# Count-matrix products interleaved with the edge slots: how many PSUM sums are in flight, where they lie, and when VectorE takes them

A Trainium2 kernel in raw Bass, reviewed for correctness before it was run.

## The reference

~~~python
import numpy as np
import jax
import jax.numpy as jnp
def _softmax(x, axis=-1):
    return jax.nn.softmax(x, axis=axis)
def _gelu(x):
    return jax.nn.gelu(x, approximate=True)
def _silu(x):
    return jax.nn.silu(x)
def _sigmoid(x):
    return jax.nn.sigmoid(x)
def _layernorm(x, axis=-1, eps=1e-05):
    m = jnp.mean(x, axis=axis, keepdims=True)
    v = jnp.var(x, axis=axis, keepdims=True)
    return (x - m) / jnp.sqrt(v + eps)
def _scatter_add(tgt, idx, src, axis=0):
    return tgt.at[idx].add(src)
def _segment_sum(src, seg, n):
    return jax.ops.segment_sum(src, seg, n)
kernel_name = 'mk_gnn_preln_d2_gnn_r8_128614'
def setup_inputs(seed: int=0):
    np.random.seed(seed)
    _w = jnp.asarray
    def _rec_inputs():
        import jax
        import jax.numpy as jnp
        _gk = jax.random.key(seed)
        x = -0.0005121 + 1.001 * jax.random.normal(jax.random.fold_in(_gk, 1), (12500, 64), jnp.float32)
        src = jax.random.randint(jax.random.fold_in(_gk, 2), (400000,), 0, 12500, jnp.int32)
        dst = jax.random.randint(jax.random.fold_in(_gk, 3), (400000,), 0, 12500, jnp.int32)
        _o = jnp.argsort(dst, stable=True)
        src = src[_o]
        dst = dst[_o]
        edge_attr_16 = 0.000196303 + 1.00016 * jax.random.normal(jax.random.fold_in(_gk, 12), (400000, 16), jnp.float32)
        edge_type_16 = jax.random.randint(jax.random.fold_in(_gk, 14), (400000,), 0, 16, jnp.int32)
        return (x, src, dst, edge_attr_16, edge_type_16)
    x, src, dst, edge_attr_16, edge_type_16 = _rec_inputs()
    def _L0_gnn_setup():
        import jax, jax.numpy as jnp
        import numpy as np
        N_NODES = 6250
        N_EDGES = 100000
        D_IN = 64
        D_OUT = 64
        NUM_RELS = 16
        key = jax.random.key(seed)
        k1, k2, k3, k4, k5 = jax.random.split(key, 5)
        feat = jax.random.normal(k1, (N_NODES, D_IN), dtype=jnp.float32)
        weight = jax.random.normal(k2, (NUM_RELS, D_IN, D_OUT), dtype=jnp.float32) * 0.05
        src = jax.random.randint(k3, (N_EDGES,), 0, N_NODES, dtype=jnp.int32)
        dst = jax.random.randint(k4, (N_EDGES,), 0, N_NODES, dtype=jnp.int32)
        etypes = jax.random.randint(k5, (N_EDGES,), 0, NUM_RELS, dtype=jnp.int32)
        return {'feat': feat, 'weight': weight, 'src': src, 'dst': dst, 'etypes': etypes}
    _L0_gnn_all = _L0_gnn_setup()
    _L0_gnn_in = {k: v for k, v in _L0_gnn_all.items() if k in ('weight',)}
    del _L0_gnn_all
    def _L1_gnn_setup():
        import jax, jax.numpy as jnp
        import numpy as np
        N_NODES = 12500
        N_EDGES = 200000
        IN_CH = 64
        OUT_CH = 64
        EDGE_DIM = 16
        key = jax.random.key(seed)
        ks = jax.random.split(key, 8)
        x = jax.random.normal(ks[0], (N_NODES, IN_CH), dtype=jnp.float32)
        edge_index = jax.random.randint(ks[1], (2, N_EDGES), 0, N_NODES, dtype=jnp.int64)
        edge_attr = jax.random.normal(ks[2], (N_EDGES, EDGE_DIM), dtype=jnp.float32)
        W_l = jax.random.normal(ks[3], (IN_CH, OUT_CH), dtype=jnp.float32) / np.sqrt(IN_CH)
        b_l = jnp.zeros((OUT_CH,), dtype=jnp.float32)
        W_r = jax.random.normal(ks[4], (IN_CH, OUT_CH), dtype=jnp.float32) / np.sqrt(IN_CH)
        W_e = jax.random.normal(ks[5], (EDGE_DIM, OUT_CH), dtype=jnp.float32) / np.sqrt(EDGE_DIM)
        b_e = jax.random.normal(ks[6], (OUT_CH,), dtype=jnp.float32) * 0.01
        return {'x': x, 'edge_index': edge_index, 'edge_attr': edge_attr, 'W_l': W_l, 'b_l': b_l, 'W_r': W_r, 'W_e': W_e, 'b_e': b_e}
    _L1_gnn_all = _L1_gnn_setup()
    _L1_gnn_in = {k: v for k, v in _L1_gnn_all.items() if k in ('W_l', 'b_l', 'W_r', 'W_e', 'b_e')}
    del _L1_gnn_all
    return {'x': x, 'src': src, 'dst': dst, 'edge_attr_16': edge_attr_16, 'edge_type_16': edge_type_16, 'L0_gnn_weight': _L0_gnn_in['weight'], 'L1_gnn_W_l': _L1_gnn_in['W_l'], 'L1_gnn_b_l': _L1_gnn_in['b_l'], 'L1_gnn_W_r': _L1_gnn_in['W_r'], 'L1_gnn_W_e': _L1_gnn_in['W_e'], 'L1_gnn_b_e': _L1_gnn_in['b_e']}
def reference(x, src, dst, edge_attr_16, edge_type_16, L0_gnn_weight, L1_gnn_W_l, L1_gnn_b_l, L1_gnn_W_r, L1_gnn_W_e, L1_gnn_b_e):
    import jax
    import jax.numpy as jnp
    def _L0_gnn_ref(feat, weight, src, dst, etypes):
        import jax, jax.numpy as jnp
        import numpy as np
        N_NODES = 6250
        N_EDGES = 100000
        D_IN = 64
        D_OUT = 64
        NUM_RELS = 16
        num_rels = weight.shape[0]
        h_src = feat[src]
        msg = jnp.zeros((h_src.shape[0], weight.shape[2]), dtype=feat.dtype)
        for r in range(num_rels):
            mask = etypes == r
            msg = msg + h_src * mask[:, None].astype(feat.dtype) @ weight[r]
        out = jax.ops.segment_sum(msg, dst, num_segments=feat.shape[0])
        return out
    def _L1_gnn_ref(x, edge_index, edge_attr, W_l, b_l, W_r, W_e, b_e):
        import jax, jax.numpy as jnp
        import numpy as np
        N_NODES = 12500
        N_EDGES = 200000
        IN_CH = 64
        OUT_CH = 64
        EDGE_DIM = 16
        N = x.shape[0]
        row, col = (edge_index[0], edge_index[1])
        x_j = x[row]
        agg = jax.ops.segment_sum(x_j, col, num_segments=N)
        cnt = jax.ops.segment_sum(jnp.ones((row.shape[0],), x.dtype), col, num_segments=N)
        mean = agg / jnp.maximum(cnt, 1.0)[:, None]
        out = mean @ W_l + b_l + x @ W_r
        e = edge_attr @ W_e + b_e
        out = out + jnp.zeros_like(out).at[col].set(e)
        return out
    edge_index = jnp.stack([src, dst])
    h = jnp.maximum(_layernorm(x, axis=-1), 0.0)
    x = x + _L0_gnn_ref(h, L0_gnn_weight, src, dst, edge_type_16)
    h = jnp.maximum(_layernorm(x, axis=-1), 0.0)
    x = x + _L1_gnn_ref(h, edge_index, edge_attr_16, L1_gnn_W_l, L1_gnn_b_l, L1_gnn_W_r, L1_gnn_W_e, L1_gnn_b_e)
    return x
_drawn_inputs = setup_inputs
def setup_inputs(seed=0):
    import zlib
    import numpy as np
    out = dict(_drawn_inputs(seed))
    spreads = {'L1_gnn_b_l': (0.0, 0.1)}
    factors = {'L1_gnn_b_e': 8.0}
    for name, (base, spread) in spreads.items():
        noise = np.random.default_rng([zlib.crc32(name.encode()), seed]).standard_normal(out[name].shape)
        drawn = base * np.exp(spread * noise) if base else spread * noise
        out[name] = jnp.asarray(drawn.astype(out[name].dtype))
    for name, factor in factors.items():
        out[name] = (out[name] * factor).astype(out[name].dtype)
    return out
~~~

## The kernel before

This version passed the check below.

Parts that the change does not touch are left out, as marked.

~~~python
from contextlib import ExitStack
import concourse.bass as bass
from concourse import mybir
ALU = mybir.AluOpType
ACT = mybir.ActivationFunctionType
AX = mybir.AxisListType.X
F32 = mybir.dt.float32
I32 = mybir.dt.int32
U32 = mybir.dt.uint32
BF16 = mybir.dt.bfloat16
P = 128
G = 5
NG = 5
K = G * NG
WIN = 128
TB = 7
EPS = 1e-5
WD = 2
GRAIN = 16
WU = 2
WINS = 16
def gnn_two_layers(nc, x, src, dst, edge_attr, edge_type, w_rel, w_l, b_l, w_r, w_e, b_e, out):
    N, D = x.shape
    E = src.shape[0]
    R = w_rel.shape[0]
    A = edge_attr.shape[1]
    S = E // (P * K)
    NT = -(-N // P)
    NN = NT * P
    FULL = N // P
    PART = N - FULL * P
    WB = P // WD
    UB = WB // WU
    NP = NT // 2
    HW = NT * WD
    RUNS = E // GRAIN
    NODE_BITS = (N - 1).bit_length()
    MAXRUN = RUNS - P // GRAIN
    AHEAD = 3
    RUNS_AT, KEY_STEPS = 16, 9
    RING, UNIT_BANKS = WINS // WU, (2, 3, 4)
    SLOTS = S * NG
    UNITS = (NT + 2) * UB
    BANK_TILES = 4
    NB = NT // TB
    CNT = D
    M0 = D + 1 + A
    HALF = R * D // 2
    assert S * P * K == E and NB * TB == NT and NB % 2 == 0 and HALF == 512
    assert FULL == NT - 1 and S <= P and WIN == P and NT % 2 == 0 and WD == 2 and 2 * NODE_BITS < 32
    FP, FR = 125, RUNS // 125
    HC = 5
    assert FP * FR == RUNS and FR % (2 * HC) == 0
    HOLD = TB * P
    ROOM = HOLD + 3 * P
    DRIFT = P
    PER = N // S
    assert PER * S == N
    ready = [min(S, -(-(HOLD * (n + 1) + DRIFT) // PER)) for n in range(NB)]
    batch_of = [min(n for n in range(NB) if s < ready[n]) for s in range(S)]
    shift_at = [ready[n] * NG + 1 for n in range(NB)]
    def unit_slot(b, u):
        return ((b + 2) * UB + u) * SLOTS // UNITS
    units_at = [[(b, u) for b in range(-2, NT) for u in range(UB) if unit_slot(b, u) == c] for c in range(SLOTS)]
    full_at = [unit_slot(b, UB - 1) for b in range(NT)]
    turn_at = [unit_slot(2 * m - 1, UB - 1) - 1 for m in range(NP)]
    runs_at = [NG] + [unit_slot(2 * m - 2, RUNS_AT) for m in range(1, NP)]
    taken = set(turn_at) | {c + 1 for c in turn_at}
    mid_at = []
    for n in range(NB):
        def free_from(c, more):
            while any(c + i in taken for i in range(more + 1)):
                c += 1
            return c
        at = {"x1a": free_from(shift_at[n] + 1, 1)}
        at["x1b"] = free_from(at["x1a"] + 2, 1)
        at["sq"] = at["x1b"] + 2
        at["std"] = at["sq"] + 1
        at["norm"] = at["std"] + 1
        at["h"] = at["norm"] + 1
        at["hTa"] = free_from(at["h"] + 1, 1)
        at["hTb"] = free_from(at["hTa"] + 2, 1)
        at["pend"] = at["hTb"] + 2
        at["basea"] = free_from(at["hTb"] + 2, 2)
        at["baseb"] = free_from(at["basea"] + 3, 2)
        at["split"] = at["baseb"] + 3
        at["done"] = at["split"] + 2
        mid_at.append(at)
    bank_uses = sorted([(turn_at[m], "turn", m) for m in range(NP)]
                       + [(mid_at[n][k], k, n) for n in range(NB) for k in ("x1a", "x1b", "hTa", "hTb", "basea", "baseb")])
    bank_use = {(k, i): order for order, (c, k, i) in enumerate(bank_uses)}
    LAST = mid_at[NB - 1]["done"]
    early = [sum(mid_at[n]["done"] <= full_at[b] + 1 for n in range(NB)) for b in range(NT)]
    first_early = min(b for b in range(NT) if early[b])
    assert all(early[b] for b in range(first_early, NT)) and max(early) < NB
    EACH, MOST_TILES, ROOM_TILES, STORE_SLOTS, LOAD_SLOTS = 26, 28, TB, 4, 3
    ROOMS, ROOM_SB = 6, -(-ROOM_TILES * P // K)
    HEAD, HEAD_WHOLE = 5, 3
    done = [0] * NT
    mults = []
    mults_at = [[] for c in range(LAST)]
    early_mult = {}
    for c in range(LAST):
        left = EACH
        while left:
            if not mults or mults[-1]["at"] == mults[-1]["t1"]:
                if len(mults) >= 2 and mults[-2]["end"] + 2 > c:
                    break
                b = first_early + len(early_mult)
                if b < NT and c > full_at[b]:
                    mults.append({"b": b, "t0": 0, "at": 0, "t1": early[b] * TB, "early": True})
                    early_mult[b] = len(mults) - 1
                else:
                    known = sum(mid_at[n]["done"] <= c for n in range(NB)) * TB
                    least = 3 * TB if c < SLOTS - 65 else 2 * TB if c < SLOTS - 20 else TB
                    can = [b for b in range(HEAD_WHOLE, NT) if c >= full_at[b] + STORE_SLOTS + LOAD_SLOTS
                           and c > mid_at[b // TB]["split"] and (b < first_early or b in early_mult)
                           and known - done[b] >= least]
                    if not can or not ROOM_SB * NG + LOAD_SLOTS <= c < SLOTS - AHEAD - 2:
                        break
                    b = max(can, key=lambda b: (min(known - done[b], MOST_TILES), -b))
                    mults.append({"b": b, "t0": done[b], "at": done[b], "t1": min(known, done[b] + MOST_TILES),
                                  "early": False})
            m = mults[-1]
            n = min(left, m["t1"] - m["at"])
            mults_at[c].append((len(mults) - 1, m["at"], m["at"] + n))
            left -= n
            m["at"] += n
            if m["at"] == m["t1"]:
                m["end"] = c
                done[m["b"]] = m["t1"]
    for b, k in early_mult.items():
        assert full_at[b] < mults[k]["end"] <= full_at[b] + 6 and mults[k]["end"] + 1 < mid_at[b // TB]["pend"]
    late_mults = [k for k, m in enumerate(mults) if not m["early"]]
    late_pieces = [(k, t) for k in late_mults for t in range(mults[k]["t0"], mults[k]["t1"], ROOM_TILES)]
    late_piece = {piece: i for i, piece in enumerate(late_pieces)}
    late_load_at = [[] for c in range(SLOTS)]
    for c in range(LAST):
        for k, t0, t1 in mults_at[c]:
            for t in range(t0, t1):
                if (k, t) in late_piece:
                    late_load_at[c - LOAD_SLOTS].append(late_piece[k, t])
    PIECE = NT // 2
    LATE = (NB - 1) * TB
    cuts = [[c for c in (done[b], PIECE, LATE if b < HEAD else NT) if c >= done[b]] for b in range(NT)]
    pieces = [(b, t0, t1) for b in range(HEAD) for t0, t1 in zip(cuts[b], cuts[b][1:]) if t0 < t1]
    N_HEAD = len(pieces)
    pieces += [(b, LATE, NT) for b in range(HEAD)]
    pieces += [(b, t0, t1) for b in range(HEAD, NT) for t0, t1 in zip(cuts[b], cuts[b][1:]) if t0 < t1]
    last_piece = [max(i for i, piece in enumerate(pieces) if piece[0] == b) for b in range(NT)]
    PLACES, WORK_PLACES, TAIL_BANKS = 7, 3, (2, 3, 4, 0, 1)
    table0 = nc.dram_tensor("rel_table", (NN * R, D), F32, kind="Internal").ap()
    table1 = nc.dram_tensor("y_table", (NN, D), F32, kind="Internal").ap()
    ends = nc.dram_tensor("edge_ends", (E,), I32, kind="Internal").ap()
    runs = nc.dram_tensor("edge_runs", (RUNS, P), I32, kind="Internal").ap()
    counts = [nc.dram_tensor(f"counts{h}", (NT // 2 * P, NT * P), BF16, kind="Internal").ap() for h in range(2)]
    with ExitStack() as ctx:
        def sb(name, shape, dt=F32):
            return ctx.enter_context(nc.sbuf_tensor(name, shape, dt))
        def sem(name):
            return ctx.enter_context(nc.semaphore(name))
        SUMC = NN + WIN
        arena = sb("arena", [P, 2 * SUMC + 3 * NT * D // 2])
        sum0, sum1, work = arena[:, 0:SUMC], arena[:, SUMC:2 * SUMC], arena[:, 2 * SUMC:]
        x_sb = sb("x_sb", [P, NT, D])
        idx, rel, last = (work[:, i * S * K:(i + 1) * S * K].rearrange("p (s k) -> p s k", k=K) for i in range(3))
        idx = idx.bitcast(I32)
        packed = rel.bitcast(I32)
        y3 = work[:, :].bitcast(BF16).rearrange("p (t c) -> p t c", t=NT)
        msg = sb("msg", [P, K, M0])
# ... lines 171 to 193 left out
        WIN_F = (P + HW) // 2
        MID = 3 * TB * D
        IN_BATCH = 11
# ... lines 197 to 241 left out
        y3d = arena[:, o:o + NT * 3 * D // 2].bitcast(BF16).rearrange("p (t c) -> p t c", t=NT)
        pend = arena[:, o:o + NT * 3 * D // 2].rearrange("p (t c) -> p t c", t=NT)[:, :, 0:D]
        o += NT * 3 * D // 2
        IN_ARENA = WINS - IN_BATCH
        assert o + IN_ARENA * WIN_F <= 2 * SUMC
        wins = [arena[:, o + i * WIN_F:o + (i + 1) * WIN_F].bitcast(BF16) for i in range(IN_ARENA)]
        wins += [batch[:, MID + i * WIN_F:MID + (i + 1) * WIN_F].bitcast(BF16) for i in range(IN_BATCH)]
# ... lines 249 to 254 left out
        ps = ctx.enter_context(nc.psum_tensor("ps", [P, 8, 512], F32))
# ... lines 256 to 301 left out
        NSTEPS = 6
        NORM = ["sum", "cen", "sq", "var", "std", "rstd", "norm"]
        FA = family("table", NORM + ["hT", "relu", "rows", "actout", "dveout"])
        FB = family("mid", NORM + ["cols", "sumT", "x1", "cnt", "inv", "h", "hT", "back", "sign", "bias", "base",
                                   "y", "yhi", "xbase", "res1", "ymid", "ylow", "bank", "evicted", "mean", "pend"])
        FC = family("fin", ["cols1", "turned", "mean", "res"])
        FK = family("keys", ["staged", "own"])
        FU = family("unit", ["onehots", "done", "out"])
        FE = family("mult", ["done", "parts", "piece", "res"])
        roomed = [sem(f"roomed{q}") for q in range(ROOMS)]
        FT = family("tail", ["piece"])
# ... lines 313 to 317 left out
        LY = [family(f"ly{n}", ["free", "staged", "oh", "win", "acc", "attr", "attr_used"]) for n in range(2)]
# ... lines 319 to 324 left out
        MOST = S * -(-N // WIN)
# ... lines 326 to 355 left out
            return b // 2 * 16
        def added(s):
            return 1 + s + 2 * batch_of[s]
        def summed(n):
            return 1 + ready[n] + 2 * n
        def bank_free(eng, kind, i):
            if bank_use[kind, i] > 0:
                eng.wait_ge(FB["evicted"], bank_use[kind, i])
        def bank_full(eng, kind, i):
            eng.wait_ge(FB["bank"], bank_use[kind, i] + 1)
        def bank_evicted(eng, kind, i):
            eng.wait_ge(FB["evicted"], bank_use[kind, i] + 1)
        def has_pend(n):
            return (n + 1) * TB > first_early
        def pends(n):
            return sum(has_pend(i) for i in range(n + 1))
        def half_tiles(h):
            return (0, BANK_TILES) if h == "a" else (BANK_TILES, TB)
        def sum_cols(n, r0, r1, t0, t1):
            return sums2[n % 2][r0:r1, t0 * P:t1 * P]
        def bank_cols(r, t0, t1, c0, c1):
            return ps[0:r, 7, :].rearrange("p (t c) -> p t c", c=P)[:, 0:t1 - t0, c0:c1]
        def slots(v, s, g):
            return v[:, bass.ds(s, 1), g * G:g * G + G].rearrange("p s k -> p (s k)")
        def tiles(v, n):
            return v[:, bass.ds(n * TB, TB), :]
        def node_cols(v, r0, r1, n):
            return v[r0:r1, bass.ds(n * TB * P, TB * P)].rearrange("r (t p) -> r t p", p=P)
        def tile_cols(b, h, c):
            return ps[:, 4 * b + 2 * h:4 * b + 2 * h + 2, :].rearrange("p q c -> p (q c)")[:, 0:TB * P].rearrange(
                "p (t c) -> p t c", c=P)[:, :, 0:c]
        def spread(v):
            return v.unsqueeze(2).broadcast_to([P, TB, D])
        def unit_cols(b, u):
            q = UNIT_BANKS[(b * UB + u) % len(UNIT_BANKS)]
            return ps[:, q, :].rearrange("p (w c) -> p w c", w=WU)[:, :, 0:HW]
        def mult_bank(k):
            return ps[:, 5 + k % 2, 0:3 * D]
        def room_read(eng, i):
            k, t = late_pieces[i]
            if t + ROOM_TILES >= mults[k]["t1"]:
                eng.wait_ge(FE["done"], k + 1)
            else:
                eng.wait_ge(FE["piece"], i + 1 - sum(j < k for j in late_mults))
        def tail_bank(b):
            return ps[:, TAIL_BANKS[b % len(TAIL_BANKS)], 0:3 * D]
        def gather_group(pool, ly, got, table, t, g):
            pool.wait_ge(ly["staged"], t * NG + (g + 1))
            pool.nop(nofuse=True)
            for k in range(g * G, g * G + G):
                pool.indirect_dma_start(
                    msg[:, k, 0:D], None, table,
                    bass.IndirectOffsetOnAxis(ap=istage[:, k:k + 1].bitcast(U32), axis=0)).then_inc(got[g], 16)
        def product_group(pe, ly, got, rows, t, g, bank=0, attr_by_act=False):
            pe.wait_ge(got[g], (t + 1) * (16 * G))
            pe.wait_ge(ly["oh"], t * NG + (g + 1))
            if attr_by_act:
                pe.wait_ge(ly["attr_used"], t * NG + (g + 2))
            for k in range(g * G, g * G + G):
                mm = pe.matmul(ps[0:rows, bank, 0:WIN], msg[:, k, 0:rows], onehot[:, k, :],
                               start=(k == 0), stop=(k == K - 1))
            mm.then_inc(ly["free"], 1)
        def stage_group(ly, s, t, g, eng, copy):
            eng.wait_ge(ly["free"], t * NG + (g + 1))
            copy(istage[:, g * G:g * G + G], slots(idx, s, g)).then_inc(ly["staged"], 1)
        def window_group(dve, ly, rows, s, t, g, attr_by_act=False):
            dve.wait_ge(ly["free"], t * NG + (g + 1))
            if rows > D and not attr_by_act:
                if g == 0:
                    dve.wait_ge(ly["attr"], (t + 1) * 16)
                nc.vector.tensor_tensor(
                    msg[:, g * G:g * G + G, D + 1:M0], attr[:, g * G:g * G + G, :],
                    slots(last, s, g).unsqueeze(2).broadcast_to([P, G, A]), ALU.mult).then_inc(ly["attr_used"], 1)
            for k in range(g * G, g * G + G):
                where = rel[:, bass.ds(s, 1), k:k + 1].rearrange("p s k -> p (s k)")
# ... lines 431 to 450 left out
        FIND_STEPS, MARK_STEPS, BEFORE_STEPS = 9, 7, 2
# ... lines 452 to 540 left out
        def norm_step(dve, f, n, h, k):
# ... lines 542 to 545 left out
            if k == 1:
                dve.wait_ge(f["sum"], n + 1)
                if f is FB and n_from(n, 2):
                    dve.wait_ge(ystored[h], (n - h) * 8)
                nc.vector.scalar_tensor_tensor(out=cen[:, h], in0=spread(stat[:, h, 0, :]), scalar=-1.0 / D, in1=xin,
                                               op0=ALU.mult, op1=ALU.add).then_inc(f["cen"], 1)
            if k == 2:
                dve.wait_ge(f["cen"], n + 1)
                if f is FB and n_from(n, 2):
                    dve.wait_ge(f["hT"], n - 1)
                nc.vector.tensor_tensor(sqr[:, h], cen[:, h], cen[:, h], ALU.mult).then_inc(f["sq"], 1)
# ... lines 557 to 562 left out
            if k == 5:
                dve.wait_ge(f["rstd"], n + 1)
                if f is FA and n_from(n, 2):
                    dve.wait_ge(f["hT"], n - 1)
                if f is FA:
# ... lines 568 to 631 left out
        def _(sp):
# ... lines 633 to 664 left out
            def load_piece(i):
                b, t0, t1 = pieces[i]
                if i < WORK_PLACES:
                    sp.wait_ge(got[0][NG - 1], S * 16 * G)
                    sp.wait_ge(LY[0]["attr_used"], SLOTS + 1)
                    sp.wait_ge(LY[0]["oh"], SLOTS)
                    room_read(sp, len(late_pieces) - 1)
                elif i < PLACES:
                    h = (i - WORK_PLACES) // 2
                    sp.wait_ge(cstored[h], NT // 2 * 16)
                    sp.wait_ge(FE["done"], early_mult[NT - 2 + h] + 1)
                else:
                    sp.wait_ge(FT["piece"], i - PLACES + 1)
                sp.dma_start(places[i % PLACES][:, 0:(t1 - t0) * P],
                             counts_of(b, t0, t1)).then_inc(cloaded[i % PLACES], 16)
            def load_room(i):
                k, t0 = late_pieces[i]
                b, t1 = mults[k]["b"], min(t0 + ROOM_TILES, mults[k]["t1"])
                sp.wait_ge(cstored[b % 2], stores_of(b) + 16)
                if i < ROOMS:
# ... lines 685 to 691 left out
            with sp.If(dense > 0):
                for c in range(-NG, SLOTS):
                    if c % NG == 1 and c // NG + 1 < S:
                        load_attr(c // NG + 1, c // NG + 1)
                    if c in full_at:
                        store_counts(full_at.index(c))
                    if c >= 0:
                        for i in late_load_at[c]:
                            load_room(i)
                    if c == SLOTS - AHEAD:
                        for i in range(WORK_PLACES):
                            load_piece(i)
                for i in range(WORK_PLACES, len(pieces)):
                    load_piece(i)
            with sp.Else():
# ... lines 707 to 717 left out
        def _(act):
# ... lines 719 to 738 left out
            def take_rows(m, q, n, h):
                for t in range(TB):
                    if n_from(m, 0):
# ... lines 742 to 744 left out
                        nc.scalar.copy(tbuf[:, t, 0], ps[:, 4 + 2 * ((q + t) % 2), :]).then_inc(FA["actout"], 1)
                    if t == 3 and before_end(n, 1):
                        deviation(act, FA, n + 1, 1 - h)
            deviation(act, FA, 0, 0)
# ... lines 749 to 754 left out
            def write_unit(b, u):
                h = b % 2
                if u == 0 and b >= 2:
                    act.wait_ge(cstored[h], stores_of(b))
                    if b - 2 >= first_early:
                        act.wait_ge(FE["done"], early_mult[b - 2] + 1)
                act.wait_ge(FU["done"], b * UB + (u + 1))
                nc.scalar.copy(
# ... lines 763 to 779 left out
            def take_y_half(n, half):
# ... lines 781 to 783 left out
                if has_pend(n):
                    act.wait_ge(FB["pend"], pends(n))
                nc.scalar.copy(mcen[:, t0:t1], bank_cols(P, t0, t1, D, 2 * D)).then_inc(FB["y"], 1)
                nc.scalar.copy(y3d[:, n * TB + t0:n * TB + t1, 0:D],
                               bank_cols(P, t0, t1, D, 2 * D)).then_inc(FB["y"], 1)
            def mid_slot(c):
                for n in range(NB):
                    at = mid_at[n]
                    if c == at["std"]:
                        act.wait_ge(FB["var"], n + 1)
# ... lines 794 to 803 left out
            with act.If(dense > 0):
                for b in range(TB):
                    act.wait_ge(tstored[b], 16 * NB)
                for c in range(AHEAD):
                    attr_group(0, c)
                for c in range(LAST):
                    s, g = (c + AHEAD) // NG, (c + AHEAD) % NG
                    if s < S:
# ... lines 812 to 814 left out
                    if c < SLOTS:
                        for b, u in units_at[c]:
                            if b >= 0:
                                write_unit(b, u)
                    if s < S and g == 0:
                        attr_group(s, g)
                for j in range(NB - 1):
# ... lines 822 to 862 left out
        def _(pe):
            def hist_step(c, q, first=False, end=False):
                pe.wait_ge(s_hoh, c + 1)
                for k in range(HC):
                    mm = pe.matmul(ps[:, 7, 0:NP], hoh[:, q, k, 0:P], hoh[:, q, k, P:P + NP],
                                   start=(k == 0 and first), stop=(k == HC - 1 and end))
                mm.then_inc(s_hmm, 1)
            HS = FR // HC
# ... lines 871 to 875 left out
            hist_step(HS - 2, 0)
            hist_step(HS - 1, 1, end=True)
            pe.wait_ge(s_hist, 1)
            pe.matmul(ps[0:NP, 6, 0:P], hist[:, :], ones[:, :], start=True, stop=True).then_inc(s_tot, 1)
# ... lines 880 to 920 left out
            def count_unit(b, u):
                pe.wait_ge(FU["onehots"], b * UB + (u + 1))
                if b * UB + u >= len(UNIT_BANKS):
                    pe.wait_ge(FU["out"], b * UB + u - len(UNIT_BANKS) + 1)
                for w in range(WU):
                    i = u % RING * WU + w
# ... lines 927 to 933 left out
                pe.transpose(ps[:, 7, P:2 * P], keys[:, 1, :], ident[:, :]).then_inc(FB["bank"], 1)
            def mid_slot(c):
                for n in range(NB):
                    for half in "ab":
                        t0, t1 = half_tiles(half)
                        if c == mid_at[n]["x1" + half]:
                            pe.wait_ge(s_add, summed(n))
                            bank_free(pe, "x1" + half, n)
                            pe.nop(nofuse=True)
                            for t in range(t0, t1):
                                mm = pe.transpose(bank_cols(P, t0, t1, 0, M0)[:, t - t0, :],
                                                  sum_cols(n, 0, M0, t, t + 1), ident[0:M0, 0:M0])
                            mm.then_inc(FB["bank"], 1)
                        if c == mid_at[n]["hT" + half]:
                            pe.wait_ge(FB["h"], n + 1)
                            bank_free(pe, "hT" + half, n)
                            pe.nop(nofuse=True)
                            for t in range(t0, t1):
                                mm = pe.transpose(bank_cols(D, t0, t1, 0, P)[:, t - t0, :], msqr[:, t, :], ident[:, :])
                            mm.then_inc(FB["bank"], 1)
                        if c == mid_at[n]["base" + half]:
                            bank_free(pe, "base" + half, n)
                            bank_evicted(pe, "hT" + half, n)
                            pe.wait_ge(FB["sign"], 2 * n + ("ab".index(half) + 1))
                            pe.nop(nofuse=True)
                            for t in range(t0, t1):
                                mm = pe.matmul(bank_cols(P, t0, t1, 0, P)[:, t - t0, :], sum_cols(n, 0, M0, t, t + 1),
                                               wcomb[0:M0].rearrange("f q d -> f (q d)"), start=True, stop=True)
                            mm.then_inc(FB["bank"], 1)
            def mult_slot(c):
                for k, ta, tb in mults_at[c]:
                    m = mults[k]
                    b = m["b"]
                    if ta == m["t0"]:
                        pe.wait_ge(FB["ylow"], m["t1"] // TB)
                        if m["early"]:
                            pe.wait_ge(FU["out"], (b + 1) * UB)
                        if k >= 2:
                            pe.wait_ge(FE["parts"], k - 1)
                    for t in range(ta, tb):
                        if m["early"]:
                            weights = cblk[:, b % 2, t, :]
                        else:
                            q = (t - m["t0"]) % ROOM_TILES
                            i = late_piece[k, t - q]
                            if q == 0:
                                pe.wait_ge(roomed[i % ROOMS], (i // ROOMS + 1) * 16)
                            weights = rooms[i % ROOMS][:, q, :]
                        mm = pe.matmul(mult_bank(k), weights, y3d[:, t, :], start=(t == m["t0"]), stop=(t == m["t1"] - 1))
                        if t == m["t1"] - 1:
                            mm.then_inc(FE["done"], 1)
                        elif not m["early"] and q == ROOM_TILES - 1:
                            mm.then_inc(FE["piece"], 1)
            def tail_matmul(i, t):
                b, t0, t1 = pieces[i]
                if t == done[b]:
                    pe.wait_ge(FU["out"], NT * UB)
                    pe.wait_ge(s_add, added(S - 1) + 1)
                    if b >= len(TAIL_BANKS):
                        pe.wait_ge(FC["mean"], b - len(TAIL_BANKS) + 1)
                if t == t0:
                    pe.wait_ge(cloaded[i % PLACES], (i // PLACES + 1) * 16)
                    pe.wait_ge(FB["ylow"], -(-t1 // TB))
                mm = pe.matmul(tail_bank(b), places[i % PLACES].rearrange("p (t n) -> p t n", n=P)[:, t - t0, :],
                               y3d[:, t, :], start=(t == done[b]), stop=(t == NT - 1))
                if t == t1 - 1:
                    mm.then_inc(FT["piece"], 1)
            with pe.If(dense > 0):
                head = [(i, t) for i in range(N_HEAD) for t in range(*pieces[i][1:])]
                each = -(-len(head) // (LAST - SLOTS - 2))
                for c in range(LAST):
                    if c in turn_at:
                        turn_keys(turn_at.index(c))
                    mid_slot(c)
                    if c < SLOTS:
                        for b, u in units_at[c]:
# ... lines 1010 to 1012 left out
                    if c < SLOTS:
                        s = c // NG
                        if c % NG == 0 and s >= 2:
                            pe.wait_ge(s_add, added(s - 2) + 1)
                        product_group(pe, LY[0], got[0], M0, s, c % NG, s % 2, attr_by_act=True)
# ... lines 1018 to 1020 left out
                pe.wait_ge(FB["ylow"], NB)
                for i in range(N_HEAD, len(pieces)):
                    for t in range(*pieces[i][1:]):
                        tail_matmul(i, t)
# ... lines 1025 to 1062 left out
        def _(dve):
# ... lines 1064 to 1142 left out
            def take_rows(m, q, n, h):
                k = 0
                for t in range(TB):
                    if before_end(n, 1) and t != 4:
                        norm_step(dve, FA, n + 1, 1 - h, k)
                        k += 1
# ... lines 1149 to 1167 left out
            def make_keys(m, k):
# ... lines 1169 to 1194 left out
                ins.then_inc(FK["own"], 1)
                if k == KEY_STEPS - 1 and m + 1 < NP:
                    stage_runs(m + 1)
            def take_keys(m):
# ... lines 1199 to 1265 left out
            def add_pend(n):
# ... lines 1267 to 1270 left out
                dve.wait_ge(FB["bias"], n + 1)
                dve.wait_ge(FE["parts"], early_mult[b1 - 1] + 1)
                nc.vector.tensor_tensor(part, pend[:, b0:b1, :], inv_cnt[:, b0:b1].unsqueeze(2).broadcast_to(
                    [P, b1 - b0, D]), ALU.mult).then_inc(FB["mean"], 1)
                dve.wait_ge(FB["mean"], pends(n))
                xt = x_sb[:, b0:b1, :]
                nc.vector.tensor_tensor(xt, xt, part, ALU.add).then_inc(FB["pend"], 1)
            def base_half(n, half):
                t0, t1 = half_tiles(half)
# ... lines 1280 to 1282 left out
                if has_pend(n):
                    dve.wait_ge(FB["pend"], pends(n))
                xt = x_sb[:, n * TB + t0:n * TB + t1, :]
                nc.vector.tensor_tensor(xt, xt, bank_cols(P, t0, t1, 0, D), ALU.add).then_inc(FB["evicted"], 1)
            def split_first(n):
                part = y3d[:, n * TB:(n + 1) * TB, :]
                dve.wait_ge(FB["y"], 4 * n + 4)
                if has_pend(n):
                    dve.wait_ge(FB["pend"], pends(n))
                else:
                    dve.wait_ge(FB["h"], n + 1)
# ... lines 1294 to 1301 left out
            def mid_slot(c):
                for n in range(NB):
                    at = mid_at[n]
                    if c == shift_at[n] and n < NB - 1:
                        shift_sums(n)
                    for half in "ab":
# ... lines 1308 to 1313 left out
                    if c == at["norm"]:
                        scale(n)
                    if c == at["pend"] and has_pend(n):
                        add_pend(n)
                    for half in "ab":
# ... lines 1319 to 1324 left out
            def mult_result(k):
                m = mults[k]
                b = m["b"]
                dve.wait_ge(FE["done"], k + 1)
                three = mult_bank(k).rearrange("p (q d) -> p d q", q=3)
                if m["early"]:
                    nc.vector.tensor_reduce(pend[:, b, :], three, AX, ALU.add).then_inc(FE["parts"], 1)
                    return
                i = late_mults.index(k)
                if i >= 2:
                    dve.wait_ge(FE["res"], i - 1)
                nc.vector.tensor_reduce(red2[:, i % 2], three, AX, ALU.add).then_inc(FE["parts"], 1)
                dve.wait_ge(FE["parts"], k + 1)
                bank_evicted(dve, "baseb", b // TB)
                xt = x_sb[:, b, :]
                nc.vector.scalar_tensor_tensor(out=xt, in0=red2[:, i % 2], scalar=inv_cnt[:, b:b + 1], in1=xt,
                                               op0=ALU.mult, op1=ALU.add).then_inc(FE["res"], 1)
            def tail_result(b):
                dve.wait_ge(FT["piece"], last_piece[b] + 1)
                if b >= 4:
                    dve.wait_ge(FC["res"], b - 3)
                nc.vector.tensor_reduce(red[:, b % 4], tail_bank(b).rearrange("p (q d) -> p d q", q=3), AX,
                                        ALU.add).then_inc(FC["mean"], 1)
                dve.wait_ge(FC["mean"], b + 1)
                xt = x_sb[:, b, :]
                nc.vector.scalar_tensor_tensor(out=xt, in0=red[:, b % 4], scalar=inv_cnt[:, b:b + 1], in1=xt,
                                               op0=ALU.mult, op1=ALU.add).then_inc(FC["res"], 1)
            dve.wait_ge(s_edges, 3)
            dve.wait_ge(s_rowno, 2)
            with dve.If(dense > 0):
                for b in range(TB):
                    dve.wait_ge(tstored[b], 16 * NB)
                stage_runs(0)
                nc.vector.memset(sums2[0][0:M0, :], 0.0).then_inc(s_add, 1)
                dve.wait_ge(s_ones, 1)
                for c in range(AHEAD):
                    window_group(dve, LY[0], M0, 0, 0, c, attr_by_act=True)
                for c in range(LAST):
                    if c % NG == 1 and NG < c <= SLOTS + 1:
                        add_superblock(c // NG - 1)
                    mid_slot(c)
                    s, g = (c + AHEAD) // NG, (c + AHEAD) % NG
                    if s < S:
                        window_group(dve, LY[0], M0, s, s, g, attr_by_act=True)
                    if c < SLOTS:
                        for b, u in units_at[c]:
                            if b >= 0:
                                unit_onehots(b, u)
                            if u % 2 == 0 and u // 2 < KEY_STEPS and b % 2 == 1 and b + 1 < NT:
                                make_keys((b + 1) // 2, u // 2)
                            if u == UB - 1 and b % 2 == 1 and b + 1 < NT:
                                take_keys((b + 1) // 2)
                    for k, m in enumerate(mults):
                        if c == m["end"] + 1:
                            mult_result(k)
                bank_evicted(dve, "baseb", NB - 1)
                dve.wait_ge(FB["ylow"], NB)
                dve.wait_ge(FE["res"], len(late_mults))
                for b in range(NT):
                    tail_result(b)
            with dve.Else():
                for b in range(TB):
                    dve.wait_ge(tstored[b], 16 * NB)
                dve.wait_ge(s_ones, 1)
                find_last(dve)
                mark_last(dve)
                nc.vector.memset(sum1[:, :], 0.0).then_inc(LY[1]["acc"], 1)
                windows(dve, LY[0], sum0, M0)
                n_steps = dve.value_load(steps[0:1, S - 1:S, 1], min_val=1, max_val=MOST)
                dve.wait_ge(LY[0]["acc"], n_steps + 1)
                dve.sem_inc(s_end, 1)
                def split_y(n, h, k):
                    part = y3[:, bass.ds(n * TB, TB), :]
                    if k == 0:
                        dve.wait_ge(FB["y"], n + 1)
                        dve.wait_ge(FB["yhi"], n + 1)
                        nc.vector.tensor_tensor(tiles(x_sb, n), tiles(x_sb, n), tile_cols(0, h, P)[:, :, 0:D],
                                                ALU.add).then_inc(FB["xbase"], 1)
                    if k == 1:
                        nc.vector.tensor_tensor(hb[:, h], cen[:, h], part[:, :, 0:D], ALU.subtract).then_inc(FB["res1"], 1)
                    if k == 2:
                        dve.wait_ge(FB["res1"], n + 1)
                        nc.vector.tensor_copy(part[:, :, D:2 * D], hb[:, h]).then_inc(FB["ymid"], 1)
                    if k == 3:
                        dve.wait_ge(FB["ymid"], n + 1)
                        nc.vector.tensor_tensor(part[:, :, 2 * D:3 * D], hb[:, h], part[:, :, D:2 * D],
                                                ALU.subtract).then_inc(FB["ylow"], 1)
                def mid_batch(n, h):
                    dve.wait_ge(FB["sumT"], n + 1)
                    sums = tile_cols(0, h, M0)
                    nc.vector.tensor_tensor(tiles(x_sb, n), tiles(x_sb, n), sums[:, :, 0:D], ALU.add).then_inc(FB["x1"], 1)
# ... lines 1416 to 1420 left out
                    for k in range(NSTEPS):
                        norm_step(dve, FB, n, h, k)
                        if n_from(n, 1) and k == 4:
                            split_y(n - 1, 1 - h, 0)
                            split_y(n - 1, 1 - h, 1)
                        if n_from(n, 1) and k == 5:
                            split_y(n - 1, 1 - h, 2)
                            split_y(n - 1, 1 - h, 3)
# ... lines 1429 to 1460 left out
def kernel(**inputs):
# ... lines 1462 to 1468 left out
    for name in names:
        a = np.ascontiguousarray(inputs[name])
        arrays[f"in_{name}"] = a
        args.append(nc.dram_tensor(f"in_{name}", a.shape, mybir.dt.from_np(a.dtype), kind="ExternalInput").ap())
    out = nc.dram_tensor("out_x", inputs["x"].shape, F32, kind="ExternalOutput").ap()
# ... lines 1474 to 1477 left out
~~~

## The change

The products of the count blocks with the split y table run in the gaps of the edge loop, and only two sums could be open at a time, one each in PSUM banks 5 and 6. The change keeps four sums: each is 192 columns wide, so two fit side by side in a 512-column bank. VectorE takes a sum two slots after its last matmul instead of one. This gives TensorE more slack before it must wait for a place and lets the planner pack the 26 matmuls per slot more densely.

~~~diff
--- before.py
+++ after.py
@@ -95,17 +95,18 @@
     assert all(early[b] for b in range(first_early, NT)) and max(early) < NB
     EACH, MOST_TILES, ROOM_TILES, STORE_SLOTS, LOAD_SLOTS = 26, 28, TB, 4, 3
     ROOMS, ROOM_SB = 6, -(-ROOM_TILES * P // K)
     HEAD, HEAD_WHOLE = 5, 3
+    SUMS, TAKEN = 4, 3
     done = [0] * NT
     mults = []
     mults_at = [[] for c in range(LAST)]
     early_mult = {}
     for c in range(LAST):
         left = EACH
         while left:
             if not mults or mults[-1]["at"] == mults[-1]["t1"]:
-                if len(mults) >= 2 and mults[-2]["end"] + 2 > c:
+                if len(mults) >= SUMS and mults[-SUMS]["end"] + TAKEN > c:
                     break
                 b = first_early + len(early_mult)
                 if b < NT and c > full_at[b]:
                     mults.append({"b": b, "t0": 0, "at": 0, "t1": early[b] * TB, "early": True})
@@ -129,9 +130,10 @@
             if m["at"] == m["t1"]:
                 m["end"] = c
                 done[m["b"]] = m["t1"]
     for b, k in early_mult.items():
-        assert full_at[b] < mults[k]["end"] <= full_at[b] + 6 and mults[k]["end"] + 1 < mid_at[b // TB]["pend"]
+        assert full_at[b] < mults[k]["end"] <= full_at[b] + 6 and mults[k]["end"] + TAKEN - 1 < mid_at[b // TB]["pend"]
+    assert all(m["end"] + TAKEN - 1 < LAST for m in mults)
     late_mults = [k for k, m in enumerate(mults) if not m["early"]]
     late_pieces = [(k, t) for k in late_mults for t in range(mults[k]["t0"], mults[k]["t1"], ROOM_TILES)]
     late_piece = {piece: i for i, piece in enumerate(late_pieces)}
     late_load_at = [[] for c in range(SLOTS)]
@@ -389,9 +391,9 @@
         def unit_cols(b, u):
             q = UNIT_BANKS[(b * UB + u) % len(UNIT_BANKS)]
             return ps[:, q, :].rearrange("p (w c) -> p w c", w=WU)[:, :, 0:HW]
         def mult_bank(k):
-            return ps[:, 5 + k % 2, 0:3 * D]
+            return ps[:, 5 + k % 2, k // 2 % 2 * 3 * D:(k // 2 % 2 + 1) * 3 * D]
         def room_read(eng, i):
             k, t = late_pieces[i]
             if t + ROOM_TILES >= mults[k]["t1"]:
                 eng.wait_ge(FE["done"], k + 1)
@@ -967,10 +969,10 @@
                     if ta == m["t0"]:
                         pe.wait_ge(FB["ylow"], m["t1"] // TB)
                         if m["early"]:
                             pe.wait_ge(FU["out"], (b + 1) * UB)
-                        if k >= 2:
-                            pe.wait_ge(FE["parts"], k - 1)
+                        if k >= SUMS:
+                            pe.wait_ge(FE["parts"], k - SUMS + 1)
                     for t in range(ta, tb):
                         if m["early"]:
                             weights = cblk[:, b % 2, t, :]
                         else:
@@ -1374,9 +1376,9 @@
                                 make_keys((b + 1) // 2, u // 2)
                             if u == UB - 1 and b % 2 == 1 and b + 1 < NT:
                                 take_keys((b + 1) // 2)
                     for k, m in enumerate(mults):
-                        if c == m["end"] + 1:
+                        if c == m["end"] + TAKEN - 1:
                             mult_result(k)
                 bank_evicted(dve, "baseb", NB - 1)
                 dve.wait_ge(FB["ylow"], NB)
                 dve.wait_ge(FE["res"], len(late_mults))
~~~

## The check

The check is the build for the chip, then a run in the instruction-level simulator with its race detector on. The run must end, and the outputs must be finite and agree with the reference within bounds. The ways it can end:

A. it passes
B. a data race: two accesses to the same memory (SBUF, PSUM or DRAM) that nothing orders, a PSUM bank conflict among them
C. a semaphore race: a wait that different increments can meet, or an increment or clear that is not ordered with a wait and can change what the wait sees
D. deadlock or hang: instructions wait on each other for ever, whether the build finds the cycle, the simulator stops, or the run times out
E. NaN or inf turns up in an output or on the way
F. wrong values: finite, but they differ from the reference by more than the check allows
G. a read of memory that was never written or still holds another tile's data, or an access out of bounds
H. the build refuses the kernel: no space, an operand or instruction that the hardware rules do not allow, or a check of the builder such as low-precision accumulation
I. the chip stops the program with an error

## The review, before the run

Sizes: NT = 98, NB = 14, S = 125, SLOTS = 625, UB = 32, about 5 units per slot.

**PSUM banks 5 and 6 (least trust).** TensorE writes them in `mult_slot`. VectorE reads them in `mult_result` with `tensor_reduce(..., three, ...)`.

- The new place is `ps[:, 5 + k % 2, k // 2 % 2 * 3 * D:...]`. Sums k and k+2 share a bank on all 128 partitions, in columns 0:192 and 192:384.
- Before, `if k >= 2: wait_ge(FE["parts"], k - 1)` meant sum k-2 had been read before sum k touched its bank.
- Now `wait_ge(FE["parts"], k - SUMS + 1)` covers only sums up to k-4, which protects the same columns but not the same bank.
- VectorE's read of sum k waits only for `FE["done"] >= k + 1`. That says nothing about sum k+2.

The plan does produce the overlap. Take a run of 21-tile late products at 26 per slot:
- Sum k ends in slot c with 21 tiles.
- Sum k+1 takes 5 tiles in c and 16 in c+1.
- Sum k+2 takes 10 in c+1 and 11 in c+2.
- VectorE reads sum k in its slot `m["end"] + TAKEN - 1` = c+2.

The planner's `mults[-SUMS]["end"] + TAKEN > c` holds sum k+2 back only on account of sum k-2. With 28-tile products, sum k+2 also starts by about c+2.

Indirect ordering does not close this:
- TensorE's unit work in slot c+2 can depend on `FU["onehots"]` from VectorE's slot c+2. VectorE issues those before `mult_result` in that slot, so TensorE may proceed while the read is pending.
- In the other direction, `ly["free"]` and the eight-unit one-hot ring lag by more than a slot, so they do not place the read after the writes of c+1 and c+2.

The Trainium skill's PSUM page says two engines on one bank and quadrant collide even at disjoint columns. The code elsewhere keeps to this: bank 7 is serialised through `bank_use` and `evicted`. This place breaks it.

**Accumulation bits.** `start=(t == m["t0"])` clears the bits of the whole bank, the other half included. Products run one after another on TensorE, so sum k-2 has had its last matmul before sum k starts. The clear leaves data in place, so values are sound.

**Counts.** Each `mult_result` increments `FE["parts"]` once, in order of k, so `k - 3` means results 0 to k-4 are done. The `red2` reuse through `FE["res"] >= i - 1` is unchanged and right.

**pend.** `add_pend` comes in VectorE's mid slot, before results of the same slot. The assert `end + TAKEN - 1 < pend` is strict. Roughly, an early product ends by 43.75n + 62 and pend comes at about 45n + 69, so it holds.

**Early deadline.** An early product has at most 13 × 7 = 91 tiles. Even when held to full_at + 3 it ends by full_at + 6. `write_unit(b, 0)` is then at +6 or +7, and its fourth unit falls in a later slot, so no cycle through three unit banks follows.

**Rooms.** At most four pieces start per slot. Piece i-6 therefore finishes in a slot before piece i, and SyncE's wait cannot block the attr load that this slot needs. The `FE["piece"]` arithmetic still holds, since all cuts are multiples of 7.

**End of the loop.** The last early product ends by about slot 630, and LAST lies beyond 640. The new assert holds and no result is dropped.

**Deadlock.** Sum k starts at slot e(k-4) + 3 or later and waits for a VectorE result in slot e(k-4) + 2. The wait points backwards.

**Shapes and numerics.** Columns end at 384 of 512. The reduce view is unchanged, and each group overwrites on start. Regrouping alters only fp32 order.

Chances: A 13%, B 78%, C 1%, D 2%, E 1%, F 2%, G 1%, H 2%, I 0%.

Forecast: B.

## The result

The version failed with a data race.

~~~text
PsumBankConflict: PSUM bank conflict (core 0): DVE READ(ps) and the earlier PE WRITE(ps) both use PSUM bank 5, partitions 0-31, and nothing orders them: the earlier instruction is PE instruction #3497 and engine DVE is only synchronized with PE instructions through #3465. Two engines may not access one 2048-byte PSUM bank within the same 32-partition quadrant at the same time, reads included and whether or not their bytes overlap (here partitions 0-127 on PE and 0-127 on DVE): the bank is one single-ported RAM per partition and the hardware does not arbitrate. On trn2 the NEFF runs to completion and NRT reports TRAINIUM_NC_ERROR_TYPE_PSUM_COLLISION (NRT_EXEC_COMPLETED_WITH_ERR, code 1004), a colliding read can return corrupted data and a colliding Activation or DVE write is mostly dropped; measured for every pairing of a PE write, an Activation read or write and a DVE read or write in one block, clean across quadrants and across banks. Order the two with a semaphore wait, or put them on different banks. (neuron-cc's scheduler fences such pairs, in a pass concourse does not run; Tile serializes the accesses to each PSUM bank.)
Prior Instruction I-30636 :  PE Matmult out=[dt.float32@ps_set+2752:[[4096, 128], [1, 192]]] in=[dt.bfloat16@arena_set+30976:[[69504, 128], [1, 192]], dt.bfloat16@arena_set+52096:[[69504, 128], [1, 128]]] start_tensor_calc=False stop_tensor_calc=False tile_size=(128, 128) tile_position=(0, 0) 
Current Instruction I-62435 : DVE TensorReduce wait:S[mult_done]>=17 out=[dt.float32@arena_set+17600:[[34752, 128], [1, 64]]] in=[dt.float32@ps_set+2560:[[4096, 128], [1, 64], [64, 3]]] op=AluOpType.add axis=AxisListType.X  update:S[mult_parts]++1
~~~

## The repair

A later version passed the same check. Against the failing version:

~~~diff
--- before.py
+++ after.py
@@ -32,19 +32,19 @@
     WB = P // WD
     UB = WB // WU
     NP = NT // 2
     HW = NT * WD
     RUNS = E // GRAIN
     NODE_BITS = (N - 1).bit_length()
     MAXRUN = RUNS - P // GRAIN
     AHEAD = 3
     RUNS_AT, KEY_STEPS = 16, 9
-    RING, UNIT_BANKS = WINS // WU, (2, 3, 4)
+    RING, UNIT_BANKS = WINS // WU, (2, 3)
     SLOTS = S * NG
     UNITS = (NT + 2) * UB
     BANK_TILES = 4
     NB = NT // TB
     CNT = D
     M0 = D + 1 + A
     HALF = R * D // 2
     assert S * P * K == E and NB * TB == NT and NB % 2 == 0 and HALF == 512
     assert FULL == NT - 1 and S <= P and WIN == P and NT % 2 == 0 and WD == 2 and 2 * NODE_BITS < 32
@@ -90,28 +90,28 @@
                        + [(mid_at[n][k], k, n) for n in range(NB) for k in ("x1a", "x1b", "hTa", "hTb", "basea", "baseb")])
     bank_use = {(k, i): order for order, (c, k, i) in enumerate(bank_uses)}
     LAST = mid_at[NB - 1]["done"]
     early = [sum(mid_at[n]["done"] <= full_at[b] + 1 for n in range(NB)) for b in range(NT)]
     first_early = min(b for b in range(NT) if early[b])
     assert all(early[b] for b in range(first_early, NT)) and max(early) < NB
     EACH, MOST_TILES, ROOM_TILES, STORE_SLOTS, LOAD_SLOTS = 26, 28, TB, 4, 3
     ROOMS, ROOM_SB = 6, -(-ROOM_TILES * P // K)
     HEAD, HEAD_WHOLE = 5, 3
-    SUMS, TAKEN = 4, 3
+    SUM_BANKS, TAKEN = (4, 5, 6), 2
     done = [0] * NT
     mults = []
     mults_at = [[] for c in range(LAST)]
     early_mult = {}
     for c in range(LAST):
         left = EACH
         while left:
             if not mults or mults[-1]["at"] == mults[-1]["t1"]:
-                if len(mults) >= SUMS and mults[-SUMS]["end"] + TAKEN > c:
+                if len(mults) >= len(SUM_BANKS) and mults[-len(SUM_BANKS)]["end"] + TAKEN > c:
                     break
                 b = first_early + len(early_mult)
                 if b < NT and c > full_at[b]:
                     mults.append({"b": b, "t0": 0, "at": 0, "t1": early[b] * TB, "early": True})
                     early_mult[b] = len(mults) - 1
                 else:
                     known = sum(mid_at[n]["done"] <= c for n in range(NB)) * TB
                     least = 3 * TB if c < SLOTS - 65 else 2 * TB if c < SLOTS - 20 else TB
                     can = [b for b in range(HEAD_WHOLE, NT) if c >= full_at[b] + STORE_SLOTS + LOAD_SLOTS
@@ -144,19 +144,19 @@
                     late_load_at[c - LOAD_SLOTS].append(late_piece[k, t])
     PIECE = NT // 2
     LATE = (NB - 1) * TB
     cuts = [[c for c in (done[b], PIECE, LATE if b < HEAD else NT) if c >= done[b]] for b in range(NT)]
     pieces = [(b, t0, t1) for b in range(HEAD) for t0, t1 in zip(cuts[b], cuts[b][1:]) if t0 < t1]
     N_HEAD = len(pieces)
     pieces += [(b, LATE, NT) for b in range(HEAD)]
     pieces += [(b, t0, t1) for b in range(HEAD, NT) for t0, t1 in zip(cuts[b], cuts[b][1:]) if t0 < t1]
     last_piece = [max(i for i, piece in enumerate(pieces) if piece[0] == b) for b in range(NT)]
-    PLACES, WORK_PLACES, TAIL_BANKS = 7, 3, (2, 3, 4, 0, 1)
+    PLACES, WORK_PLACES, TAIL_BANKS = 7, 3, (2, 3, 0, 1, 4)
     table0 = nc.dram_tensor("rel_table", (NN * R, D), F32, kind="Internal").ap()
     table1 = nc.dram_tensor("y_table", (NN, D), F32, kind="Internal").ap()
     ends = nc.dram_tensor("edge_ends", (E,), I32, kind="Internal").ap()
     runs = nc.dram_tensor("edge_runs", (RUNS, P), I32, kind="Internal").ap()
     counts = [nc.dram_tensor(f"counts{h}", (NT // 2 * P, NT * P), BF16, kind="Internal").ap() for h in range(2)]
     with ExitStack() as ctx:
         def sb(name, shape, dt=F32):
             return ctx.enter_context(nc.sbuf_tensor(name, shape, dt))
         def sem(name):
@@ -386,19 +386,19 @@
         def tile_cols(b, h, c):
             return ps[:, 4 * b + 2 * h:4 * b + 2 * h + 2, :].rearrange("p q c -> p (q c)")[:, 0:TB * P].rearrange(
                 "p (t c) -> p t c", c=P)[:, :, 0:c]
         def spread(v):
             return v.unsqueeze(2).broadcast_to([P, TB, D])
         def unit_cols(b, u):
             q = UNIT_BANKS[(b * UB + u) % len(UNIT_BANKS)]
             return ps[:, q, :].rearrange("p (w c) -> p w c", w=WU)[:, :, 0:HW]
         def mult_bank(k):
-            return ps[:, 5 + k % 2, k // 2 % 2 * 3 * D:(k // 2 % 2 + 1) * 3 * D]
+            return ps[:, SUM_BANKS[k % len(SUM_BANKS)], 0:3 * D]
         def room_read(eng, i):
             k, t = late_pieces[i]
             if t + ROOM_TILES >= mults[k]["t1"]:
                 eng.wait_ge(FE["done"], k + 1)
             else:
                 eng.wait_ge(FE["piece"], i + 1 - sum(j < k for j in late_mults))
         def tail_bank(b):
             return ps[:, TAIL_BANKS[b % len(TAIL_BANKS)], 0:3 * D]
         def gather_group(pool, ly, got, table, t, g):
@@ -964,20 +964,20 @@
                             mm.then_inc(FB["bank"], 1)
             def mult_slot(c):
                 for k, ta, tb in mults_at[c]:
                     m = mults[k]
                     b = m["b"]
                     if ta == m["t0"]:
                         pe.wait_ge(FB["ylow"], m["t1"] // TB)
                         if m["early"]:
                             pe.wait_ge(FU["out"], (b + 1) * UB)
-                        if k >= SUMS:
-                            pe.wait_ge(FE["parts"], k - SUMS + 1)
+                        if k >= len(SUM_BANKS):
+                            pe.wait_ge(FE["parts"], k - len(SUM_BANKS) + 1)
                     for t in range(ta, tb):
                         if m["early"]:
                             weights = cblk[:, b % 2, t, :]
                         else:
                             q = (t - m["t0"]) % ROOM_TILES
                             i = late_piece[k, t - q]
                             if q == 0:
                                 pe.wait_ge(roomed[i % ROOMS], (i // ROOMS + 1) * 16)
                             weights = rooms[i % ROOMS][:, q, :]
@@ -985,18 +985,20 @@
                         if t == m["t1"] - 1:
                             mm.then_inc(FE["done"], 1)
                         elif not m["early"] and q == ROOM_TILES - 1:
                             mm.then_inc(FE["piece"], 1)
             def tail_matmul(i, t):
                 b, t0, t1 = pieces[i]
                 if t == done[b]:
                     pe.wait_ge(FU["out"], NT * UB)
                     pe.wait_ge(s_add, added(S - 1) + 1)
+                    if TAIL_BANKS[b % len(TAIL_BANKS)] in SUM_BANKS:
+                        pe.wait_ge(FE["parts"], len(mults))
                     if b >= len(TAIL_BANKS):
                         pe.wait_ge(FC["mean"], b - len(TAIL_BANKS) + 1)
                 if t == t0:
                     pe.wait_ge(cloaded[i % PLACES], (i // PLACES + 1) * 16)
                     pe.wait_ge(FB["ylow"], -(-t1 // TB))
                 mm = pe.matmul(tail_bank(b), places[i % PLACES].rearrange("p (t n) -> p t n", n=P)[:, t - t0, :],
                                y3d[:, t, :], start=(t == done[b]), stop=(t == NT - 1))
                 if t == t1 - 1:
                     mm.then_inc(FT["piece"], 1)
~~~

## Which parts matter

Each of these was run through the same check:

- only the part of the repair at lines 41 to 41 (from `RING, UNIT_BANKS = WINS // WU, (2, 3, 4)`) of the failing version: failed with a data race, as before
- only the part of the repair at lines 153 to 153 (from `PLACES, WORK_PLACES, TAIL_BANKS = 7, 3, (2, 3, 4, 0, 1)`) of the failing version: failed with a data race, as before
- the repair without its part at lines 41 to 41 (from `RING, UNIT_BANKS = WINS // WU, (2, 3, 4)`) of the failing version: failed with a data race ("PsumBankConflict: PSUM bank conflict (core 0): PE WRITE(ps) and the earlier Activation READ(ps) both use PSUM bank 4, partitions 0-31, and nothing orders them: the earlier instruction is Activation instruction #928 and engine PE is only synchronized with Activation instructions through #926. Two engines may not access one 2048-byte PSUM bank within the same 32-partition quadrant at the same time, reads included and whether or not their bytes overlap (here partitions 0-127 on Activation and 0-127 on PE): the bank is one single-ported RAM per partition and")
- the repair without its part at lines 153 to 153 (from `PLACES, WORK_PLACES, TAIL_BANKS = 7, 3, (2, 3, 4, 0, 1)`) of the failing version: passed the check
- the repair without its part at lines 395 to 395 (from `return ps[:, 5 + k % 2, k // 2 % 2 * 3 * D:(k // 2 % 2 + 1) * 3 * D]`) of the failing version: failed with a data race ("PsumBankConflict: PSUM bank conflict (core 0): PE WRITE(ps) and the earlier DVE READ(ps) both use PSUM bank 5, partitions 0-31, and nothing orders them: the earlier instruction is DVE instruction #5032 and engine PE is only synchronized with DVE instructions through #5030. Two engines may not access one 2048-byte PSUM bank within the same 32-partition quadrant at the same time, reads included and whether or not their bytes overlap (here partitions 0-127 on DVE and 0-127 on PE): the bank is one single-ported RAM per partition and the hardware does not arb")

## Why

**The fault.** `return ps[:, 5 + k % 2, k // 2 % 2 * 3 * D:(k // 2 % 2 + 1) * 3 * D]` puts sums k and k+2 in the same bank, in columns 0:192 and 192:384. The new wait, `pe.wait_ge(FE["parts"], k - SUMS + 1)` with `SUMS = 4`, holds sum k back only until results 0 to k-4 have been taken. That protects the same columns. It does not make sum k+2 wait for VectorE's read of sum k, although both use the same bank.

**The message, decoded.** One partition of `ps` is 4096 fp32 elements and a bank is 512.
- The read starts at 2560 = 5 × 512: bank 5, first half. Its wait is `S[mult_done]>=17`, and `mult_result` waits for `k + 1`, so it reads sum 16. Indeed 16 % 2 = 0 and 16 // 2 % 2 = 0.
- The write starts at 2752 = 2560 + 192: bank 5, second half. It is a matmul with neither start nor stop, so it lies inside a group.
- Of the sums near 16, sums 14, 18 and 22 have that place. Sum 14 ended before sum 16, which the reader has waited for. Sum 22 needs `FE["parts"]` at 19, which includes result 16 itself. The writer is therefore sum 18.

Sum 18 needed only `FE["parts"] >= 15`, that is results 0 to 14. TensorE went on through sum 17 into sum 18 while VectorE had not yet read sum 16. VectorE's read was due only in slot `m["end"] + TAKEN - 1`, two slots after the sum's end. VectorE knew of TensorE's work through #3465, and the write is #3497.

The old code had two sums in two banks and waited for `k - 1` results. Each sum thus started only after the previous sum in its bank had been read.

**The repair.** The sums go to `SUM_BANKS = (4, 5, 6)`, one per bank. Sum k waits for `k - len(SUM_BANKS) + 1` results, so result k-3, the bank's previous user, has been read. The reader still waits for `FE["done"]`. Both directions are ordered by semaphores, so this is a cure and does not merely quiet the checker.

The runs of parts show:
- Line 395 (`mult_bank`) is necessary. With the rest of the repair but the old halves, bank 5 still conflicts, this time as a TensorE write after a VectorE read. The wait for result k-3 does not cover sum k-2 in the same bank.
- Line 41 (`UNIT_BANKS` to `(2, 3)`) does nothing alone for the original race. It is necessary because the repair takes bank 4 for sums. Without it, a TensorE write in bank 4 conflicts with an Activation read.
- Line 153 (the order of `TAIL_BANKS`) is not needed: the repair passes without it, and alone it leaves the race.

The changed `FE["parts"]` wait, the planner condition with `TAKEN = 2`, and the added tail wait `pe.wait_ge(FE["parts"], len(mults))` were not run separately. By the code, the tail wait orders the tail's use of bank 4 after the last read of a sum there, a sharing that the repair itself creates.

Keeping two halves per bank while waiting for result k-2, with the planner's condition changed to match, should also order the accesses. It would bring back the old wait and leave at most two sums open (not run).

**Not settled.** The split of the 32 TensorE instructions from #3466 to #3497 over sum 17, sum 18 and other work cannot be read from the message. Nothing shows how many other pairs would conflict, or whether values would also have been wrong.

## On a chip

Yes, whenever the two accesses overlap in time: the Trainium skill's PSUM page reports that a TensorE write and a VectorE read in one bank and quadrant, even at disjoint columns, raise PSUM_COLLISION (status 1004) and mostly corrupt the read. Here that could put wrong partial sums into the result; how often the two would meet on a chip was not run.

## The review in hindsight

The review named the cause and the letter. The deciding step was to ask what the changed wait protects: "which protects the same columns but not the same bank", followed by the observation that the reader's `FE["done"]` wait says nothing about sum k+2. The run confirms exactly that pair, sums 16 and 18 in bank 5.

One weak spot is "The plan does produce the overlap". It rested on an assumed run of 21-tile late products, not on the list `mults`. The read that was caught writes to element 17600 of the arena. That is 22 × 96 fp32 elements past the y tile that the matmul reads (bf16 element 30976, fp32 element 15488), which fits `pend` and hence an early product. The missing order did not depend on the example, so the conclusion stood.

## What to carry to other kernels

When more accumulators are packed into a PSUM bank, count waits by bank and 32-partition quadrant and not by columns: the writer must wait for the last read of anything in that bank, and each read must follow every earlier write there. For each reuse distance in a wait, list which indices map to the same bank and check that the nearest one is covered. If the cure takes a bank from another use, recheck every remaining user of that bank: here the repair without its change to `UNIT_BANKS` failed with a new conflict in bank 4.
